# Reordered start-up: split short-table load, earlier w loads, one-hots first on VectorE, w cuts interleaved with the look-ups

A Trainium2 kernel in raw Bass, reviewed for correctness before it was run.

## The reference

~~~python
import numpy as np
import jax
import jax.numpy as jnp
def _softmax(x, axis=-1):
    return jax.nn.softmax(x, axis=axis)
def _gelu(x):
    return jax.nn.gelu(x, approximate=True)
def _silu(x):
    return jax.nn.silu(x)
def _sigmoid(x):
    return jax.nn.sigmoid(x)
def _layernorm(x, axis=-1, eps=1e-05):
    m = jnp.mean(x, axis=axis, keepdims=True)
    v = jnp.var(x, axis=axis, keepdims=True)
    return (x - m) / jnp.sqrt(v + eps)
def _scatter_add(tgt, idx, src, axis=0):
    return tgt.at[idx].add(src)
def _segment_sum(src, seg, n):
    return jax.ops.segment_sum(src, seg, n)
kernel_name = 'mk_dlrm_tower_d1_rec_r8_43e828'
def setup_inputs(seed: int=0):
    np.random.seed(seed)
    _w = jnp.asarray
    def _rec_inputs():
        import jax
        import jax.numpy as jnp
        _tk = jax.random.key(seed)
        dense_ctx = jax.random.normal(jax.random.fold_in(_tk, 190), (512, 16), jnp.float32)
        ids = jnp.stack([jax.random.randint(jax.random.fold_in(_tk, 200 + f), (512,), 0, v, jnp.int32) for f, v in enumerate([125000, 1000, 1250, 12500, 1250, 12500, 125000, 1250, 1250, 12500, 125000, 125000, 12500, 1000, 12500, 125000, 12500, 12500, 12500, 1250, 12500, 12500, 1250, 125000, 1000, 12500, 12500, 1000, 1000, 12500, 12500, 1000, 1000, 1000, 12500, 1250, 12500, 12500, 1250])], axis=1)
        tbl_0 = 0.05 * jax.random.normal(jax.random.fold_in(_tk, 500 + 0), (125000, 32), jnp.float32)
        tbl_1 = 0.05 * jax.random.normal(jax.random.fold_in(_tk, 500 + 1), (1000, 32), jnp.float32)
        tbl_2 = 0.05 * jax.random.normal(jax.random.fold_in(_tk, 500 + 2), (1250, 32), jnp.float32)
        tbl_3 = 0.05 * jax.random.normal(jax.random.fold_in(_tk, 500 + 3), (12500, 32), jnp.float32)
        tbl_4 = 0.05 * jax.random.normal(jax.random.fold_in(_tk, 500 + 4), (1250, 32), jnp.float32)
        tbl_5 = 0.05 * jax.random.normal(jax.random.fold_in(_tk, 500 + 5), (12500, 32), jnp.float32)
        tbl_6 = 0.05 * jax.random.normal(jax.random.fold_in(_tk, 500 + 6), (125000, 32), jnp.float32)
        tbl_7 = 0.05 * jax.random.normal(jax.random.fold_in(_tk, 500 + 7), (1250, 32), jnp.float32)
        tbl_8 = 0.05 * jax.random.normal(jax.random.fold_in(_tk, 500 + 8), (1250, 32), jnp.float32)
        tbl_9 = 0.05 * jax.random.normal(jax.random.fold_in(_tk, 500 + 9), (12500, 32), jnp.float32)
        tbl_10 = 0.05 * jax.random.normal(jax.random.fold_in(_tk, 500 + 10), (125000, 32), jnp.float32)
        tbl_11 = 0.05 * jax.random.normal(jax.random.fold_in(_tk, 500 + 11), (125000, 32), jnp.float32)
        tbl_12 = 0.05 * jax.random.normal(jax.random.fold_in(_tk, 500 + 12), (12500, 32), jnp.float32)
        tbl_13 = 0.05 * jax.random.normal(jax.random.fold_in(_tk, 500 + 13), (1000, 32), jnp.float32)
        tbl_14 = 0.05 * jax.random.normal(jax.random.fold_in(_tk, 500 + 14), (12500, 32), jnp.float32)
        tbl_15 = 0.05 * jax.random.normal(jax.random.fold_in(_tk, 500 + 15), (125000, 32), jnp.float32)
        tbl_16 = 0.05 * jax.random.normal(jax.random.fold_in(_tk, 500 + 16), (12500, 32), jnp.float32)
        tbl_17 = 0.05 * jax.random.normal(jax.random.fold_in(_tk, 500 + 17), (12500, 32), jnp.float32)
        tbl_18 = 0.05 * jax.random.normal(jax.random.fold_in(_tk, 500 + 18), (12500, 32), jnp.float32)
        tbl_19 = 0.05 * jax.random.normal(jax.random.fold_in(_tk, 500 + 19), (1250, 32), jnp.float32)
        tbl_20 = 0.05 * jax.random.normal(jax.random.fold_in(_tk, 500 + 20), (12500, 32), jnp.float32)
        tbl_21 = 0.05 * jax.random.normal(jax.random.fold_in(_tk, 500 + 21), (12500, 32), jnp.float32)
        tbl_22 = 0.05 * jax.random.normal(jax.random.fold_in(_tk, 500 + 22), (1250, 32), jnp.float32)
        tbl_23 = 0.05 * jax.random.normal(jax.random.fold_in(_tk, 500 + 23), (125000, 32), jnp.float32)
        tbl_24 = 0.05 * jax.random.normal(jax.random.fold_in(_tk, 500 + 24), (1000, 32), jnp.float32)
        tbl_25 = 0.05 * jax.random.normal(jax.random.fold_in(_tk, 500 + 25), (12500, 32), jnp.float32)
        tbl_26 = 0.05 * jax.random.normal(jax.random.fold_in(_tk, 500 + 26), (12500, 32), jnp.float32)
        tbl_27 = 0.05 * jax.random.normal(jax.random.fold_in(_tk, 500 + 27), (1000, 32), jnp.float32)
        tbl_28 = 0.05 * jax.random.normal(jax.random.fold_in(_tk, 500 + 28), (1000, 32), jnp.float32)
        tbl_29 = 0.05 * jax.random.normal(jax.random.fold_in(_tk, 500 + 29), (12500, 32), jnp.float32)
        tbl_30 = 0.05 * jax.random.normal(jax.random.fold_in(_tk, 500 + 30), (12500, 32), jnp.float32)
        tbl_31 = 0.05 * jax.random.normal(jax.random.fold_in(_tk, 500 + 31), (1000, 32), jnp.float32)
        tbl_32 = 0.05 * jax.random.normal(jax.random.fold_in(_tk, 500 + 32), (1000, 32), jnp.float32)
        tbl_33 = 0.05 * jax.random.normal(jax.random.fold_in(_tk, 500 + 33), (1000, 32), jnp.float32)
        tbl_34 = 0.05 * jax.random.normal(jax.random.fold_in(_tk, 500 + 34), (12500, 32), jnp.float32)
        tbl_35 = 0.05 * jax.random.normal(jax.random.fold_in(_tk, 500 + 35), (1250, 32), jnp.float32)
        tbl_36 = 0.05 * jax.random.normal(jax.random.fold_in(_tk, 500 + 36), (12500, 32), jnp.float32)
        tbl_37 = 0.05 * jax.random.normal(jax.random.fold_in(_tk, 500 + 37), (12500, 32), jnp.float32)
        tbl_38 = 0.05 * jax.random.normal(jax.random.fold_in(_tk, 500 + 38), (1250, 32), jnp.float32)
        _rk = jax.random.fold_in(_tk, 7)
        W_top1 = 0.0363456 * jax.random.normal(jax.random.fold_in(_tk, 801), (757, 512), jnp.float32)
        W_top2 = 0.0441942 * jax.random.normal(jax.random.fold_in(_tk, 802), (512, 256), jnp.float32)
        W_top3 = 0.0625 * jax.random.normal(jax.random.fold_in(_tk, 803), (256, 1), jnp.float32)
        b_top1 = jnp.zeros((512,), jnp.float32)
        b_top2 = jnp.zeros((256,), jnp.float32)
        return (dense_ctx, ids, tbl_0, tbl_1, tbl_2, tbl_3, tbl_4, tbl_5, tbl_6, tbl_7, tbl_8, tbl_9, tbl_10, tbl_11, tbl_12, tbl_13, tbl_14, tbl_15, tbl_16, tbl_17, tbl_18, tbl_19, tbl_20, tbl_21, tbl_22, tbl_23, tbl_24, tbl_25, tbl_26, tbl_27, tbl_28, tbl_29, tbl_30, tbl_31, tbl_32, tbl_33, tbl_34, tbl_35, tbl_36, tbl_37, tbl_38, W_top1, b_top1, W_top2, b_top2, W_top3)
    dense_ctx, ids, tbl_0, tbl_1, tbl_2, tbl_3, tbl_4, tbl_5, tbl_6, tbl_7, tbl_8, tbl_9, tbl_10, tbl_11, tbl_12, tbl_13, tbl_14, tbl_15, tbl_16, tbl_17, tbl_18, tbl_19, tbl_20, tbl_21, tbl_22, tbl_23, tbl_24, tbl_25, tbl_26, tbl_27, tbl_28, tbl_29, tbl_30, tbl_31, tbl_32, tbl_33, tbl_34, tbl_35, tbl_36, tbl_37, tbl_38, W_top1, b_top1, W_top2, b_top2, W_top3 = _rec_inputs()
    def _L0_rec_setup():
        import jax, jax.numpy as jnp
        import numpy as np
        F = 39
        def _pair_indices(f):
            row, col = ([], [])
            for i in range(f - 1):
                for j in range(i + 1, f):
                    row.append(i)
                    col.append(j)
            return (np.array(row, np.int32), np.array(col, np.int32))
        ROW, COL = _pair_indices(F)
        key = jax.random.key(seed)
        k1, k2 = jax.random.split(key)
        B, k = (1024, 32)
        P = F * (F - 1) // 2
        inputs = jax.random.normal(k1, (B, F, k), dtype=jnp.float32)
        w = jax.random.normal(k2, (k, P, k), dtype=jnp.float32)
        return {'inputs': inputs, 'w': w}
    _L0_rec_all = _L0_rec_setup()
    _L0_rec_in = {k: v for k, v in _L0_rec_all.items() if k in ('w',)}
    del _L0_rec_all
    return {'dense_ctx': dense_ctx, 'ids': ids, 'tbl_0': tbl_0, 'tbl_1': tbl_1, 'tbl_2': tbl_2, 'tbl_3': tbl_3, 'tbl_4': tbl_4, 'tbl_5': tbl_5, 'tbl_6': tbl_6, 'tbl_7': tbl_7, 'tbl_8': tbl_8, 'tbl_9': tbl_9, 'tbl_10': tbl_10, 'tbl_11': tbl_11, 'tbl_12': tbl_12, 'tbl_13': tbl_13, 'tbl_14': tbl_14, 'tbl_15': tbl_15, 'tbl_16': tbl_16, 'tbl_17': tbl_17, 'tbl_18': tbl_18, 'tbl_19': tbl_19, 'tbl_20': tbl_20, 'tbl_21': tbl_21, 'tbl_22': tbl_22, 'tbl_23': tbl_23, 'tbl_24': tbl_24, 'tbl_25': tbl_25, 'tbl_26': tbl_26, 'tbl_27': tbl_27, 'tbl_28': tbl_28, 'tbl_29': tbl_29, 'tbl_30': tbl_30, 'tbl_31': tbl_31, 'tbl_32': tbl_32, 'tbl_33': tbl_33, 'tbl_34': tbl_34, 'tbl_35': tbl_35, 'tbl_36': tbl_36, 'tbl_37': tbl_37, 'tbl_38': tbl_38, 'W_top1': W_top1, 'b_top1': b_top1, 'W_top2': W_top2, 'b_top2': b_top2, 'W_top3': W_top3, 'L0_rec_w': _L0_rec_in['w']}
def reference(dense_ctx, ids, tbl_0, tbl_1, tbl_2, tbl_3, tbl_4, tbl_5, tbl_6, tbl_7, tbl_8, tbl_9, tbl_10, tbl_11, tbl_12, tbl_13, tbl_14, tbl_15, tbl_16, tbl_17, tbl_18, tbl_19, tbl_20, tbl_21, tbl_22, tbl_23, tbl_24, tbl_25, tbl_26, tbl_27, tbl_28, tbl_29, tbl_30, tbl_31, tbl_32, tbl_33, tbl_34, tbl_35, tbl_36, tbl_37, tbl_38, W_top1, b_top1, W_top2, b_top2, W_top3, L0_rec_w):
    import jax
    import jax.numpy as jnp
    def _L0_rec_ref(inputs, w):
        import jax, jax.numpy as jnp
        import numpy as np
        F = 39
        def _pair_indices(f):
            row, col = ([], [])
            for i in range(f - 1):
                for j in range(i + 1, f):
                    row.append(i)
                    col.append(j)
            return (np.array(row, np.int32), np.array(col, np.int32))
        ROW, COL = _pair_indices(F)
        p = inputs[:, ROW, :]
        q = inputs[:, COL, :]
        return jnp.einsum('bpc,apc,bpa->bp', p, w, q)
    e = jnp.stack([tbl_0[ids[:, 0]], tbl_1[ids[:, 1]], tbl_2[ids[:, 2]], tbl_3[ids[:, 3]], tbl_4[ids[:, 4]], tbl_5[ids[:, 5]], tbl_6[ids[:, 6]], tbl_7[ids[:, 7]], tbl_8[ids[:, 8]], tbl_9[ids[:, 9]], tbl_10[ids[:, 10]], tbl_11[ids[:, 11]], tbl_12[ids[:, 12]], tbl_13[ids[:, 13]], tbl_14[ids[:, 14]], tbl_15[ids[:, 15]], tbl_16[ids[:, 16]], tbl_17[ids[:, 17]], tbl_18[ids[:, 18]], tbl_19[ids[:, 19]], tbl_20[ids[:, 20]], tbl_21[ids[:, 21]], tbl_22[ids[:, 22]], tbl_23[ids[:, 23]], tbl_24[ids[:, 24]], tbl_25[ids[:, 25]], tbl_26[ids[:, 26]], tbl_27[ids[:, 27]], tbl_28[ids[:, 28]], tbl_29[ids[:, 29]], tbl_30[ids[:, 30]], tbl_31[ids[:, 31]], tbl_32[ids[:, 32]], tbl_33[ids[:, 33]], tbl_34[ids[:, 34]], tbl_35[ids[:, 35]], tbl_36[ids[:, 36]], tbl_37[ids[:, 37]], tbl_38[ids[:, 38]]], axis=1)
    z = _L0_rec_ref(e, L0_rec_w)
    z = z.reshape(z.shape[0], -1)
    h = jnp.concatenate([z, dense_ctx], axis=1)
    h = jnp.maximum(h @ W_top1 + b_top1, 0.0)
    h = jnp.maximum(h @ W_top2 + b_top2, 0.0)
    y = h @ W_top3
    return y
_drawn_inputs = setup_inputs
def setup_inputs(seed=0):
    import zlib
    import numpy as np
    out = dict(_drawn_inputs(seed))
    spreads = {'b_top1': (0.0, 0.1), 'b_top2': (0.0, 0.1)}
    factors = {}
    for name, (base, spread) in spreads.items():
        noise = np.random.default_rng([zlib.crc32(name.encode()), seed]).standard_normal(out[name].shape)
        drawn = base * np.exp(spread * noise) if base else spread * noise
        out[name] = jnp.asarray(drawn.astype(out[name].dtype))
    for name, factor in factors.items():
        out[name] = (out[name] * factor).astype(out[name].dtype)
    return out
~~~

## The kernel before

This version passed the check below.

~~~python
import numpy as np
from contextlib import ExitStack
import concourse.bass as bass
import concourse.mybir as mybir
BATCH = 512
ITEMS = 39
DIM = 32
DENSE = 16
HIDDEN1 = 512
HIDDEN2 = 256
LANES = 128
QUAD = 4
BATCH_TILES = BATCH // LANES
BLOCKS = -(-ITEMS // QUAD)
LAST_BLOCK = BLOCKS - 1
LAST = ITEMS - 1
CHUNK_TILES = 16
STAGED = CHUNK_TILES // QUAD
WINDOW = 2 * DIM + QUAD
M1 = HIDDEN1 // LANES
M2 = HIDDEN2 // LANES
def pair_index(i, j):
    return i * (2 * ITEMS - i - 1) // 2 + j - i - 1
def mixed_of(n):
    return n // 2 if n < LAST_BLOCK else LAST_BLOCK // 2
def plan_tiles():
    lower_inside = [(3, {1: 1, 2: 2}), (0, {3: 3}), (1, {0: 0})]
    lower_mixed = (2, {0: 0, 1: 1})
    upper_inside = [(1, {0: 0, 3: 3}), (2, {1: 1}), (3, {2: 2})]
    upper_mixed = (0, {2: 2, 3: 3})
    def moved(n, one):
        return QUAD * n + one[0], {q: QUAD * n + i for q, i in one[1].items()}
    tiles = []
    for j in range(ITEMS):
        n = j // QUAD
        tiles += [(("block", b), [(j, {q: QUAD * b + q for q in range(QUAD)})]) for b in range(n)]
        if j % QUAD == QUAD - 1:
            upper = n % 2 or n == LAST_BLOCK - 1
            inside = upper_inside if upper else lower_inside
            tiles.append((("block", n), [moved(n, one) for one in inside]))
            if n % 2:
                tiles.append((("mixed", mixed_of(n)), [moved(n - 1, lower_mixed), moved(n, upper_mixed)]))
        elif j == LAST - 1:
            tiles.append((("mixed", mixed_of(n)), [moved(n, (1, {0: 0})), moved(n - 1, upper_mixed)]))
        elif j == LAST:
            tiles.append((("block", n), [moved(n, lower_mixed)]))
    return [t for k in range(0, len(tiles), 2) for t in sorted(tiles[k:k + 2], key=lambda t: factor_slot(t[0]))]
def factor_slot(factor):
    kind, k = factor
    return k if kind == "block" else BLOCKS + k % MIXED_SLOTS
MIXED_SLOTS = 2
MIXED = mixed_of(LAST_BLOCK) + 1
TILES = plan_tiles()
N_TILES = len(TILES)
PASSES = [(s, j, pairs) for s, (factor, passes) in enumerate(TILES) for j, pairs in passes]
UNITS = N_TILES // 2
ROUNDS = -(-N_TILES // QUAD)
W_CHUNKS = -(-len(PASSES) // CHUNK_TILES)
W_SLOTS = 2
CHUNK_ROUNDS = DIM // QUAD
Z_CHUNKS = -(-ROUNDS // CHUNK_ROUNDS)
Z_LAST_ROUND = [min(CHUNK_ROUNDS * (c + 1), ROUNDS) - 1 for c in range(Z_CHUNKS)]
DENSE_HALF = DENSE // 2
DENSE_ROW = DIM - DENSE_HALF
assert N_TILES % QUAD == 2 and QUAD * (ROUNDS - 1) <= DIM * (Z_CHUNKS - 1) + DENSE_ROW
PRODUCT_SLOTS = 4
SPLIT_SLOTS = 3
LOOKED_UP = 2 * QUAD
SHORT_ROWS = 1000
TABLE_CHUNKS = 8
CHUNK_ROWS = SHORT_ROWS // TABLE_CHUNKS
HALVES = 2
HALF_CHUNKS = TABLE_CHUNKS // HALVES
ONE_HOT_SLOTS = 2
GATHERED_BLOCK = LOOKED_UP // QUAD
assert CHUNK_ROWS <= LANES and CHUNK_ROWS * TABLE_CHUNKS == SHORT_ROWS
SPLITS_PER_PAIR = 4
assert {tuple(sorted((i, j))) for s, j, pairs in PASSES for i in pairs.values()} == {
    (i, j) for j in range(ITEMS) for i in range(j)}
def units_before(c):
    return PASSES[min(CHUNK_TILES * (c + 1), len(PASSES)) - 1][0] // 2 + 1
def z_place(s):
    r = s // QUAD
    return r // CHUNK_ROUNDS, s % QUAD, QUAD * (r % CHUNK_ROUNDS)
def first_round(wanted):
    return min(s for s, t in enumerate(TILES) if wanted(t)) // QUAD
def plan_turns():
    early, late = [[] for _ in range(ROUNDS)], [[] for _ in range(ROUNDS)]
    pairs = [(j, j + 1) for j in range(0, LAST - 2, 2)] + [(LAST - 2,), (LAST - 1,), (LAST,)]
    for pair in pairs:
        use = first_round(lambda t: any(j in pair for j, _ in t[1]))
        early[max(use - 1, 0)].append(("items", pair))
    for n in range(GATHERED_BLOCK):
        early[0].insert(early[0].index(("items", (QUAD * n + 2, QUAD * n + 3))) + 1, ("block", n))
    for n in range(GATHERED_BLOCK, BLOCKS):
        use = first_round(lambda t: t[0] == ("block", n) or t[0] == ("mixed", mixed_of(n)) and n * QUAD in
                          [i - i % QUAD for _, p in t[1] for i in p.values()])
        late[max(use - 1, 0)].append(("block", n))
    return early, late
EARLY_TURNS, LATE_TURNS = plan_turns()
TURN_ORDER = [t for r in range(ROUNDS) for t in EARLY_TURNS[r] + LATE_TURNS[r]]
TURN_INDEX = {t: k for k, t in enumerate(TURN_ORDER)}
ITEM_TURN = {j: TURN_INDEX[t] for t in TURN_ORDER if t[0] == "items" for j in t[1]}
ITEM_PAIRS = [t[1] for t in TURN_ORDER if t[0] == "items"]
LAST_TURN_ROUND = max(r for r in range(ROUNDS) if EARLY_TURNS[r] or LATE_TURNS[r])
MIXED_UNIT = {t[0][1]: s // 2 for s, t in enumerate(TILES) if t[0][0] == "mixed"}
def plan_fillers():
    fillers, queue = [None] * ROUNDS, []
    for r in range(ROUNDS):
        if r - 2 in Z_LAST_ROUND[:-1]:
            queue += [(m, Z_LAST_ROUND.index(r - 2)) for m in range(2)]
        if r == LAST_TURN_ROUND + 1:
            assert r - 2 >= Z_LAST_ROUND[-2]
            queue += [(2, c) for c in range(Z_CHUNKS - 1)]
        if queue and not LATE_TURNS[r]:
            fillers[r] = queue.pop(0)
    return fillers, queue
FILLERS, UNFILLED = plan_fillers()
def one_hot_index(pair, half, j):
    return HALVES * pair[0] + 2 * half + j - pair[0]
FIRST_PAIRS = sum(kind == "items" for kind, _ in EARLY_TURNS[0])
def build(nc, order, dense_t, ids, short_ids, short_tables, table_rows, tables, w_tiles, w1, b1, w2, b2, w3,
          identity, summing, placing, selecting, out):
    f32 = mybir.dt.float32
    f32r = mybir.dt.float32r
    ALU = mybir.AluOpType
    ACT = mybir.ActivationFunctionType
    with ExitStack() as stack:
        def sbuf(name, shape, dtype=f32):
            return stack.enter_context(nc.sbuf_tensor(name, shape, dtype))
        def psum(name, shape):
            return stack.enter_context(nc.psum_tensor(name, shape, f32))
        def sem(name):
            return stack.enter_context(nc.semaphore(name))
        ids_sb = sbuf("ids_sb", [LANES, BATCH_TILES, ITEMS], mybir.dt.int32)
        identity_sb = sbuf("identity_sb", [LANES, LANES])
        identity_r = sbuf("identity_r", [LANES, LANES], f32r)
        summing_sb = sbuf("summing_sb", [LANES, WINDOW])
        placing_sb = sbuf("placing_sb", [DENSE, 2, DIM])
        dense_sb = sbuf("dense_sb", [DENSE, BATCH])
        selecting_sb = sbuf("selecting_sb", [2 * DIM, (2 * QUAD - 1) * DIM])
        selecting_r = sbuf("selecting_r", [2 * DIM, (2 * QUAD - 1) * DIM], f32r)
        table_rows_sb = sbuf("table_rows_sb", [CHUNK_ROWS, TABLE_CHUNKS])
        rows_sb = sbuf("rows_sb", [LANES, BLOCKS - GATHERED_BLOCK, BATCH_TILES, QUAD, DIM])
        split_sb = sbuf("split_sb", [LANES, SPLIT_SLOTS, BATCH_TILES, 2, 2, DIM], f32r)
        stack_sb = sbuf("stack_sb", [LANES, ITEMS, BATCH], f32r)
        factor_sb = sbuf("factor_sb", [LANES, BLOCKS + MIXED_SLOTS, BATCH])
        w_raw = sbuf("w_raw", [LANES, 2, STAGED * LANES])
        w_head = sbuf("w_head", [LANES, 2, STAGED * LANES], f32r)
        w_rest = sbuf("w_rest", [LANES, 2, STAGED * LANES], f32r)
        w_parts = nc.dram_tensor("w_parts", (2, W_CHUNKS, LANES, STAGED * LANES), f32).ap()
        w_sb = sbuf("w_sb", [LANES, W_SLOTS, CHUNK_TILES, LANES], f32r)
        product_sb = sbuf("product_sb", [LANES, PRODUCT_SLOTS, 2, BATCH])
        z_w1_sb = sbuf("z_w1_sb", [LANES, 2 * Z_CHUNKS, BATCH])
        z_sb = z_w1_sb[:, 0:Z_CHUNKS, :]
        w1_sb = z_w1_sb[:, Z_CHUNKS:2 * Z_CHUNKS, :]
        short_ids_sb = z_w1_sb[0:CHUNK_ROWS, 0:LOOKED_UP, :].bitcast(mybir.dt.int32)
        short_raw = z_w1_sb[0:CHUNK_ROWS, LOOKED_UP:LOOKED_UP + LOOKED_UP // 2, :].rearrange(
            "p s (k c d) -> p (s k) c d", k=2, c=TABLE_CHUNKS)
        short_split = stack_sb[0:CHUNK_ROWS, ITEMS - LOOKED_UP:ITEMS, :].rearrange(
            "p s (c k) -> p s c k", c=TABLE_CHUNKS)
        one_hot_at = ITEMS - LOOKED_UP - ONE_HOT_SLOTS * HALF_CHUNKS
        one_hot_sb = stack_sb[0:CHUNK_ROWS, one_hot_at:ITEMS - LOOKED_UP, :].rearrange(
            "p (s c) b -> p s c b", s=ONE_HOT_SLOTS)
        w2_sb = sbuf("w2_sb", [LANES, M1, HIDDEN2])
        w3_sb = sbuf("w3_sb", [LANES, M2])
        b1_sb = sbuf("b1_sb", [LANES, M1])
        b2_sb = sbuf("b2_sb", [LANES, M2])
        y_sb = sbuf("y_sb", [1, BATCH])
        rows_flat = rows_sb[:].rearrange("p n t q d -> p (n t q d)")
        hidden1_sb = rows_flat[:, 0:M1 * BATCH].rearrange("p (m b) -> p m b", m=M1)
        hidden2_sb = rows_flat[:, M1 * BATCH:(M1 + M2) * BATCH].rearrange("p (m b) -> p m b", m=M2)
        u_ps = psum("u_ps", [LANES, 4, BATCH])
        z_ps = psum("z_ps", [LANES, BATCH])
        turn_ps = psum("turn_ps", [LANES, BATCH])
        hidden_ps = psum("hidden_ps", [LANES, 2, BATCH])
        look_up_ps = [turn_ps[0:2 * DIM, :], hidden_ps[0:2 * DIM, 0, :]]
        ending = 2 * ((UNITS - 1) % 2)
        free = 2 - ending
        hidden1_ps = [hidden_ps[:, 0, :], hidden_ps[:, 1, :], turn_ps[:], u_ps[:, free, :]]
        hidden2_ps = [u_ps[:, free + 1, :], u_ps[:, ending, :]]
        y_ps = u_ps[0:1, ending + 1, :]
        ids_loaded = sem("ids_loaded")
        constants_loaded = sem("constants_loaded")
        CONSTANT_LOADS = 4 * 16
        constants_rounded = sem("constants_rounded")
        short_tables_loaded = sem("short_tables_loaded")
        short_ids_loaded = [sem(f"short_ids_loaded_{p}") for p in range(LOOKED_UP // 2)]
        one_hots_made = sem("one_hots_made")
        one_hots_used = sem("one_hots_used")
        w1_loaded = sem("w1_loaded")
        tail_loaded = sem("tail_loaded")
        gathered = {j: sem(f"gathered_{j}") for j in range(LOOKED_UP, ITEMS)}
        heads_cut = sem("heads_cut")
        rests_cut = sem("rests_cut")
        turned = sem("turned")
        lifted = sem("lifted")
        mixed_made = sem("mixed_made")
        w_loaded = [sem(f"w_loaded_{s}") for s in range(2)]
        w_heads_cut = sem("w_heads_cut")
        w_rests_cut = sem("w_rests_cut")
        w_stored = [sem(f"w_stored_{s}") for s in range(2)]
        w_spread = [sem(f"w_spread_{s}") for s in range(W_SLOTS)]
        u_made = sem("u_made")
        multiplied = sem("multiplied")
        summed = sem("summed")
        z_kept = sem("z_kept")
        last_block_cleared = sem("last_block_cleared")
        hidden1_made = sem("hidden1_made")
        hidden1_kept = sem("hidden1_kept")
        hidden2_made = sem("hidden2_made")
        hidden2_kept = sem("hidden2_kept")
        y_made = sem("y_made")
        y_kept = sem("y_kept")
        stored = sem("stored")
        TAIL_LOADS = 6 * 16
        block = stack.enter_context(nc.Block())
        def w_chunks_before(turn):
            p = ITEM_PAIRS.index(turn[1])
            first = W_SLOTS + SPLITS_PER_PAIR * (p - 1)
            return range(min(first, W_CHUNKS) if p else 0, min(first + SPLITS_PER_PAIR, W_CHUNKS))
        def pair_rows(pair):
            q = pair[0] % QUAD
            return rows_sb[:, pair[0] // QUAD - GATHERED_BLOCK, :, q:q + len(pair), :]
        def looked_up(pair):
            return pair[0] < LOOKED_UP
        def split_slot(pair):
            return split_sb[:, ITEM_PAIRS.index(pair) % SPLIT_SLOTS, :, 0:len(pair)]
        @block.gpsimd
        def _(pool):
            pool.wait_ge(ids_loaded, 16)
            for j in range(LOOKED_UP, ITEMS):
                for t in range(BATCH_TILES):
                    pool.indirect_dma_start(
                        rows_sb[:, j // QUAD - GATHERED_BLOCK, t, j % QUAD, :], None, tables[j],
                        bass.IndirectOffsetOnAxis(ap=ids_sb[:, t, order[j]:order[j] + 1], axis=0),
                    ).then_inc(gathered[j], 16)
        @block.sync
        def _(sp):
            sp.dma_start(ids_sb[:], ids.rearrange("(t p) f -> p t f", p=LANES)).then_inc(ids_loaded, 16)
            def load_short_ids(p):
                sp.dma_start(short_ids_sb[:, 2 * p:2 * p + 2, :],
                             short_ids[2 * p:2 * p + 2, :].partition_broadcast(CHUNK_ROWS)
                             ).then_inc(short_ids_loaded[p], 16)
            load_short_ids(0)
            sp.dma_start(table_rows_sb[:], table_rows).then_inc(constants_loaded, 16)
            sp.dma_start(short_raw, short_tables.rearrange("s (p c) d -> p s c d", c=TABLE_CHUNKS)
                         ).then_inc(short_tables_loaded, 16)
            load_short_ids(1)
            sp.dma_start(identity_sb[:], identity).then_inc(constants_loaded, 16)
            sp.dma_start(selecting_sb[:], selecting).then_inc(constants_loaded, 16)
            sp.dma_start(summing_sb[:], summing).then_inc(constants_loaded, 16)
            for p in range(2, LOOKED_UP // 2):
                load_short_ids(p)
            for c in range(2):
                sp.dma_start(w_raw[:, c, :], w_tiles[c]).then_inc(w_loaded[c], 16)
            def store_parts(c):
                sp.wait_ge(w_heads_cut, c + 1)
                sp.dma_start(w_parts[0, c], w_head[:, c % 2, :].bitcast(f32)).then_inc(w_stored[c % 2], 16)
                sp.wait_ge(w_rests_cut, c + 1)
                sp.dma_start(w_parts[1, c], w_rest[:, c % 2, :].bitcast(f32)).then_inc(w_stored[c % 2], 16)
                if c + 2 < W_CHUNKS:
                    sp.dma_start(w_raw[:, c % 2, :], w_tiles[c + 2]).then_inc(w_loaded[c % 2], 16)
            def spread(c):
                sp.wait_ge(w_stored[c % 2], 32 * (c // 2 + 1))
                if c >= W_SLOTS:
                    sp.wait_ge(u_made, units_before(c - W_SLOTS))
                for copy in range(QUAD):
                    sp.dma_start(
                        w_sb[DIM * copy:DIM * (copy + 1), c % W_SLOTS, :, :].bitcast(f32)
                        .rearrange("a (g t) m -> a g (t m)", g=QUAD),
                        w_parts[copy // 2, c].rearrange("(g a) m -> a g m", g=QUAD),
                    ).then_inc(w_spread[c % W_SLOTS], 16)
            for c in range(W_SLOTS):
                store_parts(c)
            for c in range(W_SLOTS):
                spread(c)
            for c in range(W_SLOTS, W_CHUNKS):
                store_parts(c)
            sp.dma_start(w2_sb[:], w2.rearrange("(m p) n -> p m n", p=LANES)).then_inc(tail_loaded, 16)
            sp.dma_start(w3_sb[:], w3).then_inc(tail_loaded, 16)
            sp.dma_start(b1_sb[:], b1).then_inc(tail_loaded, 16)
            sp.dma_start(b2_sb[:], b2).then_inc(tail_loaded, 16)
            sp.dma_start(dense_sb[:], dense_t).then_inc(tail_loaded, 16)
            sp.dma_start(placing_sb[:], placing).then_inc(tail_loaded, 16)
            spread(W_SLOTS)
            sp.wait_ge(one_hots_made, LOOKED_UP * HALVES)
            sp.dma_start(w1_sb, w1.rearrange("c p n -> p c n")).then_inc(w1_loaded, 16)
            for c in range(W_SLOTS + 1, W_CHUNKS):
                spread(c)
            sp.wait_ge(y_kept, 1)
            sp.dma_start(out, y_sb[:]).then_inc(stored, 16)
            sp.wait_ge(stored, 16)
        @block.scalar
        def _(act):
            def cut_w_heads(c):
                act.wait_ge(w_loaded[c % 2], 16 * (c // 2 + 1))
                if c >= 2:
                    act.wait_ge(w_stored[c % 2], 32 * (c // 2))
                act.activation(w_head[:, c % 2, :], w_raw[:, c % 2, :], ACT.Copy).then_inc(w_heads_cut, 1)
            def cut_item_heads(turn):
                pair = turn[1]
                p = ITEM_PAIRS.index(pair)
                if looked_up(pair):
                    act.wait_ge(short_tables_loaded, 16)
                    act.activation(short_split[:, pair[0]:pair[-1] + 1, :, 0:DIM],
                                   short_raw[:, pair[0]:pair[-1] + 1], ACT.Copy).then_inc(heads_cut, 1)
                    return
                if p >= LOOKED_UP // 2 + SPLIT_SLOTS:
                    act.wait_ge(turned, TURN_INDEX["items", ITEM_PAIRS[p - SPLIT_SLOTS]] + 1)
                for j in pair:
                    act.wait_ge(gathered[j], 16 * BATCH_TILES)
                act.activation(split_slot(pair)[:, :, :, 0, :], pair_rows(pair), ACT.Copy).then_inc(heads_cut, 1)
            def lift(turn):
                kind, k = turn
                act.wait_ge(turned, TURN_INDEX[turn] + 1)
                if kind == "items" and looked_up(k):
                    for i, j in enumerate(k):
                        for low in (0, 2 * DIM):
                            last = act.activation(stack_sb[low:low + 2 * DIM, j, :], look_up_ps[i], ACT.Copy)
                    last.then_inc(lifted, 1)
                elif kind == "items":
                    for i, j in enumerate(k):
                        for low in (0, 2 * DIM):
                            last = act.activation(stack_sb[low:low + 2 * DIM, j, :],
                                                  turn_ps[2 * DIM * i:2 * DIM * (i + 1), :], ACT.Copy)
                    last.then_inc(lifted, 1)
                elif k < LAST_BLOCK:
                    act.activation(factor_sb[:, k, :], turn_ps[:], ACT.Copy).then_inc(lifted, 1)
                else:
                    act.activation(factor_sb[0:2 * DIM, k, :], turn_ps[0:2 * DIM, :],
                                   ACT.Copy).then_inc(lifted, 1)
            def mix(m):
                lower, upper = (2 * m, 2 * m + 1) if 2 * m + 1 < LAST_BLOCK else (LAST_BLOCK, 2 * m)
                act.wait_ge(lifted, max(TURN_INDEX["block", n] for n in (lower, upper)) + 1)
                if m >= MIXED_SLOTS:
                    act.wait_ge(multiplied, MIXED_UNIT[m - MIXED_SLOTS] + 1)
                for low, n in ((0, lower), (2 * DIM, upper)):
                    last = act.activation(factor_sb[low:low + 2 * DIM, factor_slot(("mixed", m)), :],
                                          factor_sb[low:low + 2 * DIM, n, :], ACT.Copy)
                last.then_inc(mixed_made, 1)
            def keep_z(c):
                act.wait_ge(summed, Z_LAST_ROUND[c] + 1)
                act.activation(z_sb[:, c, :], z_ps[:], ACT.Copy).then_inc(z_kept, 1)
            def lift_and_mix(turn):
                lift(turn)
                if turn[0] == "block" and turn[1] % 2:
                    mix(mixed_of(turn[1]))
            cut_item_heads(("items", ITEM_PAIRS[0]))
            act.wait_ge(constants_loaded, CONSTANT_LOADS)
            act.activation(identity_r[:], identity_sb[:], ACT.Copy).then_inc(constants_rounded, 1)
            act.activation(selecting_r[:], selecting_sb[:], ACT.Copy).then_inc(constants_rounded, 1)
            cut_item_heads(("items", ITEM_PAIRS[1]))
            for turn in EARLY_TURNS[0]:
                if turn[0] == "items":
                    for c in w_chunks_before(turn):
                        cut_w_heads(c)
                    p = ITEM_PAIRS.index(turn[1])
                    if p + 2 < FIRST_PAIRS:
                        cut_item_heads(("items", ITEM_PAIRS[p + 2]))
                lift_and_mix(turn)
            for r in range(ROUNDS):
                if r:
                    for turn in EARLY_TURNS[r]:
                        lift(turn)
                for turn in EARLY_TURNS[r + 1] if r + 1 < ROUNDS else []:
                    for c in w_chunks_before(turn):
                        cut_w_heads(c)
                    cut_item_heads(turn)
                for turn in LATE_TURNS[r]:
                    lift_and_mix(turn)
                if r - 1 in Z_LAST_ROUND:
                    keep_z(Z_LAST_ROUND.index(r - 1))
            keep_z(Z_CHUNKS - 1)
            act.wait_ge(tail_loaded, TAIL_LOADS)
            for m in range(M1):
                act.wait_ge(hidden1_made, m + 1)
                act.activation(hidden1_sb[:, m, :], hidden1_ps[m], ACT.Relu,
                               bias=b1_sb[:, m:m + 1]).then_inc(hidden1_kept, 1)
            for m in range(M2):
                act.wait_ge(hidden2_made, m + 1)
                act.activation(hidden2_sb[:, m, :], hidden2_ps[m], ACT.Relu,
                               bias=b2_sb[:, m:m + 1]).then_inc(hidden2_kept, 1)
            act.wait_ge(y_made, 1)
            act.activation(y_sb[:], y_ps, ACT.Copy).then_inc(y_kept, 1)
        @block.vector
        def _(dve):
            dve.memset(factor_sb[2 * DIM:LANES, LAST_BLOCK, :], 0.0).then_inc(last_block_cleared, 1)
            def cut_w_rests(c):
                dve.wait_ge(w_heads_cut, c + 1)
                dve.tensor_tensor(w_rest[:, c % 2, :], w_raw[:, c % 2, :], w_head[:, c % 2, :].bitcast(f32),
                                  ALU.subtract).then_inc(w_rests_cut, 1)
            def cut_item_rests(turn):
                p, pair = ITEM_PAIRS.index(turn[1]), turn[1]
                dve.wait_ge(heads_cut, p + 1)
                if looked_up(pair):
                    part = short_split[:, pair[0]:pair[-1] + 1]
                    dve.tensor_tensor(part[:, :, :, DIM:2 * DIM], short_raw[:, pair[0]:pair[-1] + 1],
                                      part[:, :, :, 0:DIM].bitcast(f32), ALU.subtract).then_inc(rests_cut, 1)
                    return
                slot = split_slot(pair)
                dve.tensor_tensor(slot[:, :, :, 1, :], pair_rows(pair), slot[:, :, :, 0, :].bitcast(f32),
                                  ALU.subtract).then_inc(rests_cut, 1)
            def multiply(k):
                factors = [TILES[s][0] for s in (2 * k, 2 * k + 1)]
                low, high = (factor_slot(f) for f in factors)
                if low == high:
                    factor = factor_sb[:, low:low + 1, :].broadcast_to([LANES, 2, BATCH])
                else:
                    factor = factor_sb[:, low:high + 1:high - low, :]
                dve.wait_ge(u_made, k + 1)
                for f in factors:
                    if f[0] == "block":
                        dve.wait_ge(lifted, TURN_INDEX[f] + 1)
                    else:
                        dve.wait_ge(mixed_made, f[1] + 1)
                    if f == ("block", LAST_BLOCK):
                        dve.wait_ge(last_block_cleared, 1)
                if k >= PRODUCT_SLOTS:
                    dve.wait_ge(summed, (k - PRODUCT_SLOTS) // 2 + 1)
                half = 2 * (k % 2)
                dve.tensor_tensor(product_sb[:, k % PRODUCT_SLOTS, :, :], u_ps[:, half:half + 2, :],
                                  factor, ALU.mult).then_inc(multiplied, 1)
            def make_one_hots(pair):
                dve.wait_ge(short_ids_loaded[ITEM_PAIRS.index(pair)], 16)
                for half in range(HALVES):
                    for j in pair:
                        n = one_hot_index(pair, half, j)
                        before = n - ONE_HOT_SLOTS
                        p, place = divmod(before, 2 * HALVES)
                        if before >= 0 and place < 2 * HALVES - 1:
                            dve.wait_ge(one_hots_used, (2 * HALVES - 1) * p + place + 1)
                        elif before >= 0:
                            dve.wait_ge(turned, TURN_INDEX["items", ITEM_PAIRS[p]] + 1)
                        for k in range(HALF_CHUNKS):
                            c = HALF_CHUNKS * half + k
                            last = dve.tensor_scalar(one_hot_sb[:, n % ONE_HOT_SLOTS, k, :], short_ids_sb[:, j, :],
                                                     table_rows_sb[:, c:c + 1], None, ALU.is_equal)
                        last.then_inc(one_hots_made, 1)
            dve.wait_ge(constants_loaded, CONSTANT_LOADS)
            for turn in EARLY_TURNS[0]:
                if turn[0] == "items":
                    cut_item_rests(turn)
                    if looked_up(turn[1]):
                        make_one_hots(turn[1])
                    for c in w_chunks_before(turn):
                        cut_w_rests(c)
            for r in range(ROUNDS):
                multiply(2 * r)
                for turn in EARLY_TURNS[r + 1] if r + 1 < ROUNDS else []:
                    for c in w_chunks_before(turn):
                        cut_w_rests(c)
                    cut_item_rests(turn)
                if 2 * r + 1 < UNITS:
                    multiply(2 * r + 1)
        @block.tensor
        def _(pe):
            def turn(what):
                kind, k = what
                pe.wait_ge(lifted, TURN_INDEX[what])
                if kind == "items" and looked_up(k):
                    pe.wait_ge(rests_cut, ITEM_PAIRS.index(k) + 1)
                    for half in range(HALVES):
                        for i, j in enumerate(k):
                            n = one_hot_index(k, half, j)
                            pe.wait_ge(one_hots_made, n + 1)
                            for m in range(HALF_CHUNKS):
                                c = HALF_CHUNKS * half + m
                                last = nc.tensor.matmul(
                                    look_up_ps[i],
                                    short_split[:, j, c, :],
                                    one_hot_sb[:, n % ONE_HOT_SLOTS, m, :],
                                    start=c == 0, stop=c == TABLE_CHUNKS - 1)
                            if (half, i) != (HALVES - 1, 1):
                                last.then_inc(one_hots_used, 1)
                elif kind == "items":
                    pe.wait_ge(rests_cut, ITEM_PAIRS.index(k) + 1)
                    for t in range(BATCH_TILES):
                        source = split_slot(k)[:, t]
                        last = nc.tensor.matmul(turn_ps[0:2 * DIM * len(k), LANES * t:LANES * (t + 1)],
                                                source.rearrange("p i h d -> p (i h d)"), identity_r[:],
                                                start=True, stop=True)
                elif k < GATHERED_BLOCK:
                    pe.wait_ge(lifted, max(ITEM_TURN[j] for j in range(QUAD * k, QUAD * (k + 1))) + 1)
                    for q in range(QUAD):
                        last = nc.tensor.matmul(turn_ps[:], selecting_r[:, DIM * (QUAD - 1 - q):DIM * (2 * QUAD - 1 - q)],
                                                stack_sb[0:2 * DIM, QUAD * k + q, :],
                                                start=q == 0, stop=q == QUAD - 1)
                else:
                    items = QUAD if k < LAST_BLOCK else 2
                    for j in range(QUAD * k, QUAD * k + items):
                        pe.wait_ge(gathered[j], 16 * BATCH_TILES)
                    for t in range(BATCH_TILES):
                        last = nc.tensor.transpose(turn_ps[0:items * DIM, LANES * t:LANES * (t + 1)],
                                                   rows_sb[:, k - GATHERED_BLOCK, t, 0:items, :].rearrange("p q d -> p (q d)"),
                                                   identity_sb[:])
                last.then_inc(turned, 1)
            first_pass = [0]
            for _, passes in TILES:
                first_pass.append(first_pass[-1] + len(passes))
            def contract(k):
                if k >= 2:
                    pe.wait_ge(multiplied, k - 1)
                for s in (2 * k, 2 * k + 1):
                    passes = TILES[s][1]
                    for n, (j, _) in enumerate(passes):
                        c, slot = divmod(first_pass[s] + n, CHUNK_TILES)
                        if slot == 0:
                            pe.wait_ge(w_spread[c % W_SLOTS], 16 * QUAD * (c // W_SLOTS + 1))
                        pe.wait_ge(lifted, ITEM_TURN[j] + 1)
                        last = nc.tensor.matmul(u_ps[:, s % 4, :], w_sb[:, c % W_SLOTS, slot, :],
                                                stack_sb[:, j, :],
                                                start=n == 0, stop=n == len(passes) - 1)
                last.then_inc(u_made, 1)
            def place_dense():
                pe.wait_ge(tail_loaded, TAIL_LOADS)
                pe.wait_ge(z_kept, Z_CHUNKS - 1)
                for half in range(2):
                    group = QUAD - 2 + half
                    nc.tensor.matmul(z_ps[DIM * group:DIM * (group + 1), :], placing_sb[:, half, :], dense_sb[:],
                                     start=True, stop=False, tile_position=(0, DIM * group))
            def add_up(r):
                tiles = range(QUAD * r, min(QUAD * (r + 1), N_TILES))
                pe.wait_ge(multiplied, tiles[-1] // 2 + 1)
                for s in tiles:
                    chunk, group, row = z_place(s)
                    if row == 0 and chunk:
                        pe.wait_ge(z_kept, chunk)
                    dense = chunk == Z_CHUNKS - 1 and group >= QUAD - 2
                    last = nc.tensor.matmul(
                        z_ps[DIM * group:DIM * (group + 1), :],
                        summing_sb[:, DIM - row:2 * DIM - row],
                        product_sb[:, (s // 2) % PRODUCT_SLOTS, s % 2, :],
                        start=row == 0 and not dense, stop=s + QUAD >= N_TILES or z_place(s + QUAD)[0] > chunk,
                        tile_position=(0, DIM * group))
                last.then_inc(summed, 1)
            def layer1(m, c):
                pe.wait_ge(w1_loaded, 16)
                pe.wait_ge(z_kept, c + 1)
                if m == 2:
                    pe.wait_ge(lifted, len(TURN_ORDER))
                last = nc.tensor.matmul(hidden1_ps[m], w1_sb[:, c, LANES * m:LANES * (m + 1)], z_sb[:, c, :],
                                        start=c == 0, stop=c == Z_CHUNKS - 1)
                if c == Z_CHUNKS - 1:
                    last.then_inc(hidden1_made, 1)
            pe.wait_ge(constants_loaded, CONSTANT_LOADS)
            pe.wait_ge(constants_rounded, 2)
            for r in range(ROUNDS):
                for what in EARLY_TURNS[r]:
                    turn(what)
                contract(2 * r)
                for what in LATE_TURNS[r]:
                    turn(what)
                if FILLERS[r]:
                    layer1(*FILLERS[r])
                if 2 * r + 1 < UNITS:
                    contract(2 * r + 1)
                if r - 2 == Z_LAST_ROUND[-2]:
                    place_dense()
                if r:
                    add_up(r - 1)
            pe.wait_ge(multiplied, UNITS - 1)
            layer1(3, 0)
            add_up(ROUNDS - 1)
            for m, c in UNFILLED:
                layer1(m, c)
            for c in range(1, Z_CHUNKS - 1):
                layer1(3, c)
            for m in range(M1):
                layer1(m, Z_CHUNKS - 1)
            for m in range(M1):
                pe.wait_ge(hidden1_kept, m + 1)
                for n in range(M2):
                    last = nc.tensor.matmul(hidden2_ps[n], w2_sb[:, m, LANES * n:LANES * (n + 1)],
                                            hidden1_sb[:, m, :], start=m == 0, stop=m == M1 - 1)
                    if m == M1 - 1:
                        last.then_inc(hidden2_made, 1)
            for n in range(M2):
                pe.wait_ge(hidden2_kept, n + 1)
                last = nc.tensor.matmul(y_ps, w3_sb[:, n:n + 1], hidden2_sb[:, n, :],
                                        start=n == 0, stop=n == M2 - 1)
            last.then_inc(y_made, 1)
def pair_of(order, i, j):
    return pair_index(min(order[i], order[j]), max(order[i], order[j])), order[i] < order[j]
def lay_out_w(w, order):
    flat = np.zeros((DIM, W_CHUNKS * CHUNK_TILES, QUAD, DIM), w.dtype)
    for k, (s, j, pairs) in enumerate(PASSES):
        for q, i in pairs.items():
            index, earlier = pair_of(order, i, j)
            flat[:, k, q, :] = w[:, index, :] if earlier else w[:, index, :].T
    flat = flat.reshape(DIM, W_CHUNKS, QUAD, STAGED * LANES)
    return np.ascontiguousarray(flat.transpose(1, 2, 0, 3).reshape(W_CHUNKS, LANES, STAGED * LANES))
def lay_out_w1(w1, order):
    rows = np.zeros((Z_CHUNKS, LANES, HIDDEN1), w1.dtype)
    for s, j, pairs in PASSES:
        chunk, group, row = z_place(s)
        for q, i in pairs.items():
            rows[chunk, DIM * group + row + q] = w1[pair_of(order, i, j)[0]]
    for half in range(2):
        start = DIM * (QUAD - 2 + half) + DENSE_ROW
        rows[-1, start:start + DENSE_HALF] = w1[ITEMS * (ITEMS - 1) // 2 + DENSE_HALF * half:][:DENSE_HALF]
    return rows
def kernel(**inputs):
    import concourse.bacc as bacc
    from concourse.bass_utils import run_bass_kernel_spmd
    given = {k: np.asarray(v) for k, v in inputs.items()}
    order = sorted(range(ITEMS), key=lambda f: given[f"tbl_{f}"].shape[0])
    short = order[:LOOKED_UP]
    assert all(given[f"tbl_{f}"].shape[0] == SHORT_ROWS for f in short)
    selecting = np.zeros((2 * DIM, (2 * QUAD - 1) * DIM), np.float32)
    for part in range(2):
        selecting[DIM * part:DIM * (part + 1), DIM * (QUAD - 1):DIM * QUAD] = np.eye(DIM)
    summing = np.zeros((LANES, WINDOW), np.float32)
    for q in range(QUAD):
        summing[DIM * q:DIM * (q + 1), DIM + q] = 1.0
    placing = np.zeros((DENSE, 2, DIM), np.float32)
    for k in range(DENSE):
        placing[k, k // DENSE_HALF, DENSE_ROW + k % DENSE_HALF] = 1.0
    arrays = {
        "dense_t": np.ascontiguousarray(given["dense_ctx"].T),
        "ids": given["ids"],
        "short_ids": np.ascontiguousarray(given["ids"][:, short].T),
        "short_tables": np.stack([given[f"tbl_{f}"] for f in short]),
        "table_rows": np.arange(SHORT_ROWS, dtype=np.float32).reshape(CHUNK_ROWS, TABLE_CHUNKS),
        "w_tiles": lay_out_w(given["L0_rec_w"], order),
        "w1": lay_out_w1(given["W_top1"], order),
        "b1": np.ascontiguousarray(given["b_top1"].reshape(M1, LANES).T),
        "w2": given["W_top2"],
        "b2": np.ascontiguousarray(given["b_top2"].reshape(M2, LANES).T),
        "w3": np.ascontiguousarray(given["W_top3"].reshape(M2, LANES).T),
        "identity": np.eye(LANES, dtype=np.float32),
        "summing": summing,
        "placing": placing,
        "selecting": selecting,
    }
    arrays.update({f"tbl_{f}": given[f"tbl_{f}"] for f in order[LOOKED_UP:]})
    nc = bacc.Bacc("TRN2", target_bir_lowering=False, num_devices=1)
    aps = {name: nc.dram_tensor(f"in_{name}", a.shape, mybir.dt.from_np(a.dtype), kind="ExternalInput").ap()
           for name, a in arrays.items()}
    out = nc.dram_tensor("out_y", (1, BATCH), mybir.dt.float32, kind="ExternalOutput").ap()
    tables = {j: aps.pop(f"tbl_{order[j]}") for j in range(LOOKED_UP, ITEMS)}
    build(nc, order=order, tables=tables, out=out, **aps)
    run = run_bass_kernel_spmd(nc, [{f"in_{name}": a for name, a in arrays.items()}], core_ids=[0])
    return run.results[0]["out_y"].reshape(BATCH, 1)
~~~

## The change

The change shortens the time before the first look-up matmul. The short tables arrive in two DMAs, the table-row constants get their own semaphore, and the first two chunks of w load earlier. VectorE makes the first one-hot before it cuts the item rests. The w cuts are then spread one per one-hot with a lag of one, in place of groups of four per pair. TensorE waits for the rounded constants only at the first block turn, which is their first use.

~~~diff
--- before.py
+++ after.py
@@ -73,9 +73,9 @@
 HALF_CHUNKS = TABLE_CHUNKS // HALVES
 ONE_HOT_SLOTS = 2
 GATHERED_BLOCK = LOOKED_UP // QUAD
 assert CHUNK_ROWS <= LANES and CHUNK_ROWS * TABLE_CHUNKS == SHORT_ROWS
-SPLITS_PER_PAIR = 4
+W_CUT_LAG = 1
 assert {tuple(sorted((i, j))) for s, j, pairs in PASSES for i in pairs.values()} == {
     (i, j) for j in range(ITEMS) for i in range(j)}
 def units_before(c):
     return PASSES[min(CHUNK_TILES * (c + 1), len(PASSES)) - 1][0] // 2 + 1
@@ -181,11 +181,12 @@
         hidden2_ps = [u_ps[:, free + 1, :], u_ps[:, ending, :]]
         y_ps = u_ps[0:1, ending + 1, :]
         ids_loaded = sem("ids_loaded")
         constants_loaded = sem("constants_loaded")
-        CONSTANT_LOADS = 4 * 16
+        CONSTANT_LOADS = 3 * 16
         constants_rounded = sem("constants_rounded")
-        short_tables_loaded = sem("short_tables_loaded")
+        table_rows_loaded = sem("table_rows_loaded")
+        short_tables_loaded = [sem(f"short_tables_loaded_{p}") for p in range(2)]
         short_ids_loaded = [sem(f"short_ids_loaded_{p}") for p in range(LOOKED_UP // 2)]
         one_hots_made = sem("one_hots_made")
         one_hots_used = sem("one_hots_used")
         w1_loaded = sem("w1_loaded")
@@ -214,12 +215,8 @@
         y_kept = sem("y_kept")
         stored = sem("stored")
         TAIL_LOADS = 6 * 16
         block = stack.enter_context(nc.Block())
-        def w_chunks_before(turn):
-            p = ITEM_PAIRS.index(turn[1])
-            first = W_SLOTS + SPLITS_PER_PAIR * (p - 1)
-            return range(min(first, W_CHUNKS) if p else 0, min(first + SPLITS_PER_PAIR, W_CHUNKS))
         def pair_rows(pair):
             q = pair[0] % QUAD
             return rows_sb[:, pair[0] // QUAD - GATHERED_BLOCK, :, q:q + len(pair), :]
         def looked_up(pair):
@@ -241,20 +238,23 @@
             def load_short_ids(p):
                 sp.dma_start(short_ids_sb[:, 2 * p:2 * p + 2, :],
                              short_ids[2 * p:2 * p + 2, :].partition_broadcast(CHUNK_ROWS)
                              ).then_inc(short_ids_loaded[p], 16)
+            def load_short_tables(k, first, end):
+                sp.dma_start(short_raw[:, first:end],
+                             short_tables[first:end].rearrange("s (p c) d -> p s c d", c=TABLE_CHUNKS)
+                             ).then_inc(short_tables_loaded[k], 16)
             load_short_ids(0)
-            sp.dma_start(table_rows_sb[:], table_rows).then_inc(constants_loaded, 16)
-            sp.dma_start(short_raw, short_tables.rearrange("s (p c) d -> p s c d", c=TABLE_CHUNKS)
-                         ).then_inc(short_tables_loaded, 16)
+            sp.dma_start(table_rows_sb[:], table_rows).then_inc(table_rows_loaded, 16)
+            load_short_tables(0, 0, 2)
+            for c in range(2):
+                sp.dma_start(w_raw[:, c, :], w_tiles[c]).then_inc(w_loaded[c], 16)
             load_short_ids(1)
-            sp.dma_start(identity_sb[:], identity).then_inc(constants_loaded, 16)
-            sp.dma_start(selecting_sb[:], selecting).then_inc(constants_loaded, 16)
-            sp.dma_start(summing_sb[:], summing).then_inc(constants_loaded, 16)
+            load_short_tables(1, 2, LOOKED_UP)
+            for constant_sb, constant in ((identity_sb, identity), (selecting_sb, selecting), (summing_sb, summing)):
+                sp.dma_start(constant_sb[:], constant).then_inc(constants_loaded, 16)
             for p in range(2, LOOKED_UP // 2):
                 load_short_ids(p)
-            for c in range(2):
-                sp.dma_start(w_raw[:, c, :], w_tiles[c]).then_inc(w_loaded[c], 16)
             def store_parts(c):
                 sp.wait_ge(w_heads_cut, c + 1)
                 sp.dma_start(w_parts[0, c], w_head[:, c % 2, :].bitcast(f32)).then_inc(w_stored[c % 2], 16)
                 sp.wait_ge(w_rests_cut, c + 1)
@@ -301,9 +301,9 @@
             def cut_item_heads(turn):
                 pair = turn[1]
                 p = ITEM_PAIRS.index(pair)
                 if looked_up(pair):
-                    act.wait_ge(short_tables_loaded, 16)
+                    act.wait_ge(short_tables_loaded[min(p, 1)], 16)
                     act.activation(short_split[:, pair[0]:pair[-1] + 1, :, 0:DIM],
                                    short_raw[:, pair[0]:pair[-1] + 1], ACT.Copy).then_inc(heads_cut, 1)
                     return
                 if p >= LOOKED_UP // 2 + SPLIT_SLOTS:
@@ -346,27 +346,26 @@
                 lift(turn)
                 if turn[0] == "block" and turn[1] % 2:
                     mix(mixed_of(turn[1]))
             cut_item_heads(("items", ITEM_PAIRS[0]))
-            act.wait_ge(constants_loaded, CONSTANT_LOADS)
-            act.activation(identity_r[:], identity_sb[:], ACT.Copy).then_inc(constants_rounded, 1)
-            act.activation(selecting_r[:], selecting_sb[:], ACT.Copy).then_inc(constants_rounded, 1)
-            cut_item_heads(("items", ITEM_PAIRS[1]))
             for turn in EARLY_TURNS[0]:
                 if turn[0] == "items":
-                    for c in w_chunks_before(turn):
-                        cut_w_heads(c)
                     p = ITEM_PAIRS.index(turn[1])
-                    if p + 2 < FIRST_PAIRS:
-                        cut_item_heads(("items", ITEM_PAIRS[p + 2]))
+                    for n in range(2 * HALVES * p, 2 * HALVES * (p + 1)):
+                        if 0 <= n - W_CUT_LAG < W_CHUNKS:
+                            cut_w_heads(n - W_CUT_LAG)
+                    if p == 0:
+                        act.wait_ge(constants_loaded, CONSTANT_LOADS)
+                        act.activation(identity_r[:], identity_sb[:], ACT.Copy).then_inc(constants_rounded, 1)
+                        act.activation(selecting_r[:], selecting_sb[:], ACT.Copy).then_inc(constants_rounded, 1)
+                    if p + 1 < FIRST_PAIRS:
+                        cut_item_heads(("items", ITEM_PAIRS[p + 1]))
                 lift_and_mix(turn)
             for r in range(ROUNDS):
                 if r:
                     for turn in EARLY_TURNS[r]:
                         lift(turn)
                 for turn in EARLY_TURNS[r + 1] if r + 1 < ROUNDS else []:
-                    for c in w_chunks_before(turn):
-                        cut_w_heads(c)
                     cut_item_heads(turn)
                 for turn in LATE_TURNS[r]:
                     lift_and_mix(turn)
                 if r - 1 in Z_LAST_ROUND:
@@ -420,37 +419,36 @@
                     dve.wait_ge(summed, (k - PRODUCT_SLOTS) // 2 + 1)
                 half = 2 * (k % 2)
                 dve.tensor_tensor(product_sb[:, k % PRODUCT_SLOTS, :, :], u_ps[:, half:half + 2, :],
                                   factor, ALU.mult).then_inc(multiplied, 1)
-            def make_one_hots(pair):
-                dve.wait_ge(short_ids_loaded[ITEM_PAIRS.index(pair)], 16)
+            def make_one_hots(j, half, n):
+                before = n - ONE_HOT_SLOTS
+                p, place = divmod(before, 2 * HALVES)
+                if before >= 0 and place < 2 * HALVES - 1:
+                    dve.wait_ge(one_hots_used, (2 * HALVES - 1) * p + place + 1)
+                elif before >= 0:
+                    dve.wait_ge(turned, TURN_INDEX["items", ITEM_PAIRS[p]] + 1)
+                for k in range(HALF_CHUNKS):
+                    c = HALF_CHUNKS * half + k
+                    last = dve.tensor_scalar(one_hot_sb[:, n % ONE_HOT_SLOTS, k, :], short_ids_sb[:, j, :],
+                                             table_rows_sb[:, c:c + 1], None, ALU.is_equal)
+                last.then_inc(one_hots_made, 1)
+            dve.wait_ge(table_rows_loaded, 16)
+            for p, pair in enumerate(ITEM_PAIRS[:LOOKED_UP // 2]):
+                dve.wait_ge(short_ids_loaded[p], 16)
                 for half in range(HALVES):
                     for j in pair:
                         n = one_hot_index(pair, half, j)
-                        before = n - ONE_HOT_SLOTS
-                        p, place = divmod(before, 2 * HALVES)
-                        if before >= 0 and place < 2 * HALVES - 1:
-                            dve.wait_ge(one_hots_used, (2 * HALVES - 1) * p + place + 1)
-                        elif before >= 0:
-                            dve.wait_ge(turned, TURN_INDEX["items", ITEM_PAIRS[p]] + 1)
-                        for k in range(HALF_CHUNKS):
-                            c = HALF_CHUNKS * half + k
-                            last = dve.tensor_scalar(one_hot_sb[:, n % ONE_HOT_SLOTS, k, :], short_ids_sb[:, j, :],
-                                                     table_rows_sb[:, c:c + 1], None, ALU.is_equal)
-                        last.then_inc(one_hots_made, 1)
-            dve.wait_ge(constants_loaded, CONSTANT_LOADS)
-            for turn in EARLY_TURNS[0]:
-                if turn[0] == "items":
-                    cut_item_rests(turn)
-                    if looked_up(turn[1]):
-                        make_one_hots(turn[1])
-                    for c in w_chunks_before(turn):
-                        cut_w_rests(c)
+                        make_one_hots(j, half, n)
+                        if n % (2 * HALVES) == 0:
+                            cut_item_rests(("items", pair))
+                        if 0 <= n - W_CUT_LAG < W_CHUNKS:
+                            cut_w_rests(n - W_CUT_LAG)
+            for pair in ITEM_PAIRS[LOOKED_UP // 2:FIRST_PAIRS]:
+                cut_item_rests(("items", pair))
             for r in range(ROUNDS):
                 multiply(2 * r)
                 for turn in EARLY_TURNS[r + 1] if r + 1 < ROUNDS else []:
-                    for c in w_chunks_before(turn):
-                        cut_w_rests(c)
                     cut_item_rests(turn)
                 if 2 * r + 1 < UNITS:
                     multiply(2 * r + 1)
         @block.tensor
@@ -480,8 +478,11 @@
                         last = nc.tensor.matmul(turn_ps[0:2 * DIM * len(k), LANES * t:LANES * (t + 1)],
                                                 source.rearrange("p i h d -> p (i h d)"), identity_r[:],
                                                 start=True, stop=True)
                 elif k < GATHERED_BLOCK:
+                    if k == 0:
+                        pe.wait_ge(constants_loaded, CONSTANT_LOADS)
+                        pe.wait_ge(constants_rounded, 2)
                     pe.wait_ge(lifted, max(ITEM_TURN[j] for j in range(QUAD * k, QUAD * (k + 1))) + 1)
                     for q in range(QUAD):
                         last = nc.tensor.matmul(turn_ps[:], selecting_r[:, DIM * (QUAD - 1 - q):DIM * (2 * QUAD - 1 - q)],
                                                 stack_sb[0:2 * DIM, QUAD * k + q, :],
@@ -542,10 +543,8 @@
                 last = nc.tensor.matmul(hidden1_ps[m], w1_sb[:, c, LANES * m:LANES * (m + 1)], z_sb[:, c, :],
                                         start=c == 0, stop=c == Z_CHUNKS - 1)
                 if c == Z_CHUNKS - 1:
                     last.then_inc(hidden1_made, 1)
-            pe.wait_ge(constants_loaded, CONSTANT_LOADS)
-            pe.wait_ge(constants_rounded, 2)
             for r in range(ROUNDS):
                 for what in EARLY_TURNS[r]:
                     turn(what)
                 contract(2 * r)
~~~

## The check

The check is the build for the chip, then a run in the instruction-level simulator with its race detector on. The run must end, and the outputs must be finite and agree with the reference within bounds. The ways it can end:

A. it passes
B. a data race: two accesses to the same memory (SBUF, PSUM or DRAM) that nothing orders, a PSUM bank conflict among them
C. a semaphore race: a wait that different increments can meet, or an increment or clear that is not ordered with a wait and can change what the wait sees
D. deadlock or hang: instructions wait on each other for ever, whether the build finds the cycle, the simulator stops, or the run times out
E. NaN or inf turns up in an output or on the way
F. wrong values: finite, but they differ from the reference by more than the check allows
G. a read of memory that was never written or still holds another tile's data, or an access out of bounds
H. the build refuses the kernel: no space, an operand or instruction that the hardware rules do not allow, or a check of the builder such as low-precision accumulation
I. the chip stops the program with an error

## The review, before the run

Sizes first. There are 186 tiles and 209 passes, so `W_CHUNKS` is 14, `UNITS` 93 and `ROUNDS` 47. `EARLY_TURNS[0]` is items (0,1), (2,3), block 0, (4,5), (6,7), block 1, (8,9), so `FIRST_PAIRS` is 5. One-hot indices run from 0 to 15.

**Coverage of the w cuts.** With `W_CUT_LAG = 1`, ScalarE cuts heads 0–2, 3–6, 7–10 and 11–13 over pairs 0 to 3. VectorE cuts rest `n - 1` after one-hot n, for n = 1 to 14. Both cut all 14 chunks in ascending order. The old `w_chunks_before` also finished by pair 3, so dropping it from the later rounds loses nothing.

**Deadlock over w, the place that deserves least trust.** Head c needs the load of chunk c, which SP issues after `w_rests_cut >= c - 1`. It also needs both stores of chunk c-2.
- The last head of pair p is c = 4p+2. It needs rest 4p, which VectorE cuts after one-hot 4p+1.
- That one-hot waits for `turned` of pair p-1. ScalarE has already lifted that pair, so the wait is met.
- On the way VectorE runs `cut_item_rests` at n = 4p, which needs `heads_cut >= p + 1`. ScalarE issued that head before lifting pair p-1, through `if p + 1 < FIRST_PAIRS`.
- For p = 0, head 2 needs rest 0 after one-hot 1, and neither of the first two one-hots waits on TensorE.
- For p = 3, head 13 needs rest 11 at n = 12, which needs `one_hots_used >= 9`. That count is complete after the third use in pair 2.
- SP's `spread(0)` and `spread(1)` wait only on stores 0 and 1. The first `u_made` wait comes after all `store_parts` calls.

No cycle is left.

**One-hot slots.** TensorE increments `one_hots_used` three times per pair; the fourth use increments `turned`. One-hots 2, 3 and 4 wait for 1, 2 and 3, and one-hot 5 waits for `turned >= 1`. The pattern repeats through one-hot 15, which waits for 11. The `p` inside `make_one_hots` is local.

**Short tables.** `short_raw[:, 0:2]` and `[:, 2:8]` are disjoint and cover eight tables with the same `(p c)` layout. `short_tables_loaded[min(p, 1)]` picks the right load for pairs 0 to 3. VectorE's rests follow through `heads_cut`.

**Aliased w1 load.** SP writes slots 6 to 11 of `z_w1_sb` after `one_hots_made` reaches 16. The rests of pair 3 are now cut after one-hot 12. That is still before one-hot 15 on the same in-order engine, so the last readers of `short_raw` and `short_ids_sb` precede the increment. ScalarE's reads are covered by VectorE's `heads_cut` wait.

**Constants.** `CONSTANT_LOADS` is 3 × 16 for identity, selecting and summing, matching three DMAs. VectorE reads only `table_rows_sb`, covered by `table_rows_loaded`. TensorE's look-ups for the first two pairs use no constant. `selecting_r` is first used at block 0, where the new `if k == 0` waits stand. `identity_r`, `identity_sb` and `summing_sb` are all used later in TensorE's order. ScalarE rounds before its first lift, so TensorE cannot starve there.

**Semaphore waits.** Load c+2 on `w_loaded[c % 2]` is issued only after chunk c is cut. Stores of chunk c+2 start only after ScalarE has seen both stores of chunk c. No later increment can stand in for an earlier one.

**Pair (8,9).** Its head is cut at p = 3 and its rest after the one-hot loop, so `heads_cut` and `rests_cut` keep pair order. The gathers depend only on `ids_loaded`.

**PSUM.** `turn_ps` and `hidden_ps[:, 0]` are still guarded by `pe.wait_ge(lifted, TURN_INDEX[what])`.

**Unchanged.** Apart from the split short-table load, the arithmetic, dtypes, operand shapes and host layouts are as before. No use of a removed name remains.

Chances: A 93%, B 2%, C 1%, D 2%, E 0.3%, F 0.7%, G 0.5%, H 0.4%, I 0.1%.
Forecast: A

## The result

The version passed the check.

## Why

No earlier try or partial run of this change is shown. The pass decides the result, and the reasons below come from the code. The variants named as slips are not run.

**The interleaved w cuts.** VectorE feeds ScalarE through SP here, and ScalarE feeds VectorE directly. In ScalarE's code, pair p cuts heads 4p-1 to 4p+2 (from 0 for p = 0, up to 13 for p = 3) after lifting every earlier turn and before lifting pair p.
- *ScalarE needs VectorE.* Head c needs load c, which `store_parts(c - 2)` issues after `w_rests_cut >= c - 1`. Rest c-2 follows one-hot c-1. For c = 4p+2 that is one-hot 4p+1, which belongs to pair p, so nothing still held back by ScalarE stands before it.
- *VectorE needs ScalarE.* Rest 4p+2 follows one-hot 4p+3 and waits for head 4p+2, which ScalarE issues before `lift` of pair p.
- *Slip.* Both engines use one `W_CUT_LAG`. With 3 on ScalarE and 1 on VectorE, head 1 would stand after the lift of pair 0. Rest 1 stands after one-hot 2 and before one-hot 3. VectorE would wait for head 1, ScalarE for `turned`, and TensorE for one-hot 3: a deadlock.

**Coverage.** One-hots run from 0 to 15, so on VectorE a lag of 1 offers chunks up to 14, and `< W_CHUNKS` stops at 13. With a lag of 3 on both engines VectorE would end at rest 12, while ScalarE, whose loop also visits pair (8,9), would still cut head 13. SP would then wait for ever at `sp.wait_ge(w_rests_cut, c + 1)` for chunk 13.

**Slots of `w_head` and `w_rest`.** `cut_w_rests` has no wait on the stores. It waits for head c, and that head waited for `w_stored[c % 2]` to reach `32 * (c // 2)`, which is both stores of every earlier chunk in the slot.

**Split short tables.** `short_tables_loaded[min(p, 1)]` gives pair 0 the first DMA and pairs 1 to 3 the second. Index 0 for every pair would leave the heads of tables 2 to 7 with no wait on the second DMA's semaphore.

**Constants.** Three DMAs bring `constants_loaded` to 48, the new `CONSTANT_LOADS`; leaving the old 64 would hang. VectorE's only constant, `table_rows_sb`, has its own wait. TensorE's first rounded constant is `selecting_r` in block 0, where the `if k == 0` waits stand. `identity_r`, `identity_sb` and `summing_sb` come later on the same engine. ScalarE rounds `identity_sb` and `selecting_sb` before its first lift, on which block 0 depends in any case.

**Reuse by w1.** The w1 load waits for `one_hots_made` to reach 16. The rests of pair 3 now come after one-hot 12, still before one-hot 15 in VectorE's order. A cut moved behind one-hot 15 would no longer be covered by that count.

The pass does not show whether start-up became faster, nor how large the numerical error was.

## On a chip

A simulator pass does not show the timing on a chip. By the skill's SBUF page, a VectorE operation in a 2-port mode can starve GpSimd of the port it needs to write DMA descriptors, so the gathers may be delayed by the VectorE work at start-up. Nothing shown measures this, nor the accuracy of the f32r products on silicon.

## The review in hindsight

The forecast of A was right. The deciding step was the count of the last head of each pair: for pairs 0 to 2, c = 4p+2 needs rest 4p, which follows one-hot 4p+1, and for p > 0 that one-hot waits for a turn which ScalarE has already lifted. The counts for `one_hots_used`, `CONSTANT_LOADS` and the w1 reuse also stand.

There is one real gap. "No cycle is left" rests on tracing ScalarE's waits on VectorE and the `heads_cut` wait. The opposite wait over w, `dve.wait_ge(w_heads_cut, c + 1)`, was not placed against ScalarE's `lift`. The code closes it: head 4p+2 is issued before pair p is lifted, and rest 4p+2 is cut only after one-hot 4p+3.

The review also stated the reuse of `w_head` only through the stores, and did not say that `w_rest` is protected indirectly by the wait that ScalarE makes before head c.

## What to carry to other kernels

When work on two engines is interleaved anew, list each engine's order and check the waits in both directions, taking the last item issued before each blocking wait. When a constant moves to its own semaphore, recount the total left on the old one and find the first use on each engine whose wait was moved. When a read moves past other instructions, check that it still precedes the increment that lets its buffer be overwritten.
